# A change to a kernel

A Trainium2 kernel in raw Bass. Each change is traced through the code before it is run; then its result is given, and at the end why.

## The inputs

The reference program's inputs, by name, type and shape:

~~~text
x: float32 [64, 256, 257, 2]
L0_tok_sqrt_eig: float32 [1, 256, 257]
L0_tok_pct: float32 [257, 256, 256]
L0_attn_K: float32 [512, 512]
L0_attn_temperature: float32 [1]
L0_attn_bias: float32 [1]
L0_ffn_W: float32 [7, 160, 160]
L0_ffn_b: float32 [7, 160]
~~~

## The kernel

This version passes the check below. Parts that the changes do not touch are left out, as marked.

~~~python
from contextlib import ExitStack
import numpy as np
import concourse.bass as bass
from concourse import mybir
F32 = mybir.dt.float32
F32R = mybir.dt.float32r
U32 = mybir.dt.uint32
ACT = mybir.ActivationFunctionType
ALU = mybir.AluOpType
AX_X = mybir.AxisListType.X
P = 128
NB, NLAT, MMAX, NLON = 64, 256, 257, 512
TILES = NLAT // P
CH = NLON // P
# ... lines 15 to 18 left out
ROW = 40
OUT_LO, OUT_W = 128, 32
FAR = 1048576.0
HALF = NLON // 2
MID = 5
WCOLS = 3 * P + 224
TJ = 8
MAGIC = 12582912.0
def wait(eng, sem, value):
# ... lines 28 to 34 stand in the diff
        def sem(name):
            return ctx.enter_context(nc.semaphore(name))
        xg = sb("xg", [P, RING1, GM * 2, P])
        pg = sb("pg", [P, RING1, GM * 2, NLAT])
# ... lines 39 to 45 stand in the diff
        scaled = sem("s1_scaled")
# ... lines 47 to 52 stand in the diff
        @block.sync
        def _(sp):
            def load(g, b):
                sp.dma_start(xg[:, b], xs_in[:, bass.ds(g * GM * 2, GM * 2), :]).then_inc(loaded[b], 16)
                sp.dma_start(pg[:, b], pct_in[:, bass.ds(g * GM * 2, GM * 2), :]).then_inc(loaded[b], 16)
# ... lines 58 to 63 stand in the diff
                    load(g0 + b, b)
            sp.wait_ge(summed, GROUPS - RING1 + 1)
            sp.dma_start(xg[:, 0, 0:2], xs_in[:, GROUPS * GM * 2:, :]).then_inc(loaded[0], 16)
            sp.dma_start(pg[:, 0, 0:2], pct_in[:, GROUPS * GM * 2:, :]).then_inc(loaded[0], 16)
        @block.vector
        def _(dve):
            def scale(g, b):
                wait(dve, summed, g - 1)
                nc.vector.tensor_tensor(
                    cg[:, b % 2], xg[:, b], se_view(g), ALU.mult).then_inc(scaled, 1)
# ... lines 74 to 85 stand in the diff
                    scale(g0 + b, b)
            dve.wait_ge(loaded[0], 32 * (GROUPS // RING1 + 1))
            dve.wait_ge(summed, GROUPS - 1)
            nc.vector.tensor_tensor(
                cg[:, 0, 0:2], xg[:, 0, 0:2],
                se[:, GROUPS * GM * 2:].unsqueeze(2).to_broadcast([P, 2, P]), ALU.mult).then_inc(scaled, 1)
# ... lines 92 to 114 left out
        def _(act):
            def copy_out(g, b):
# ... lines 117 to 121 left out
                for j in range(4):
                    nc.scalar.copy(stage[:, b % 2, 2 * j:2 * j + 2, :],
                                   bank[(b % 2) * 4 + j][:, :, :]).then_inc(copied, 1)
                act.wait_ge(copied, g * 4 + 4)
                for c in range(2):
                    act.dma_start(spec[:, bass.ds(g * GM + c * NLAT, GM), :],
# ... lines 128 to 133 stand in the diff
            act.wait_ge(summed, GROUPS + 1)
            act.wait_ge(stored[0], 32 * (GROUPS // 2))
            nc.scalar.copy(stage[:, 0, 0, :], bank[0][:, 0, :]).then_inc(copied, 1)
            act.wait_ge(copied, GROUPS * 4 + 1)
            act.dma_start(spec[:, NLAT, :], stage[0:NB, 0, 0, :]).then_inc(stored[0], 16)
            act.wait_ge(stored[0], 32 * (GROUPS // 2) + 16)
            act.wait_ge(stored[1], 32 * (GROUPS // 2))
# ... lines 141 to 168 stand in the diff
        h = sb("h", [P, 4, TILES, NLON])
        xn = sb("xn", [P, 2, TILES, NLON])
        xnhi = sb("xnhi", [P, 4, TILES, NLON], F32R)
        xnlo = sb("xnlo", [P, 4, TILES, NLON], F32R)
        xThi = sb("xThi", [P, 2, CH, NLAT], F32R)
# ... lines 174 to 202 left out
        acc3 = sb("acc3", [P, 2, 3])
        pos = sb("pos", [P, 2, 3])
# ... lines 205 to 219 stand in the diff
        pe_dft = sem("pe_dft")
        pe_xT = sem("pe_xT")
# ... lines 222 to 225 left out
        pe_rank = sem("pe_rank")
# ... lines 227 to 230 left out
        act_tanh = sem("act_tanh")
# ... lines 232 to 234 left out
        act_pos = sem("act_pos")
# ... lines 236 to 259 left out
        pool_idx = sem("pool_idx")
        pool_rec = sem("pool_rec")
# ... lines 262 to 268 stand in the diff
            eng.nop(nofuse=True)
        def slots(eng, slot):
            for i in range(FIRST, LOOP[0]):
                slot(i, i % 4, lambda n: 0 <= n < NB)
            with eng.Fori(LOOP[0], LOOP[1] - 3, 4) as i0:
                for u in range(4):
                    slot(i0 + u, (LOOP[0] + u) % 4, lambda n: True)
            for i in range(LOOP[1], LAST + 1):
# ... lines 277 to 287 stand in the diff
            for n in range(4):
                load(n, n)
            def slot(i, k, has):
                if has(i + 6):
                    sp.wait_ge(pe_dft, (i + 2) * 2 + 2)
                    load(i + 6, (k + 2) % 4)
                if has(i - 2):
                    sp.wait_ge(act_out, (i - 2) * 2 + 2)
# ... lines 296 to 307 left out
        def _(pe):
# ... lines 309 to 332 left out
            def inverse_dft(n, k):
                pe.wait_ge(x_loaded[k], n * 4 + (16 - 4 * k))
                for t in range(TILES):
                    wait(pe, dve_h, (n - 1) * 4 + 2 * t + 2)
                    for q in range(2):
                        for c in range(2):
                            last = nc.tensor.matmul(ps_dft[t][:, q * HALF:(q + 1) * HALF],
                                                    xt[:, k, c * 2 + q, t * P:(t + 1) * P],
                                                    dft[:, c * 2 + q, :], start=(c == 0), stop=(c == 1))
                    last.then_inc(pe_dft, 1)
            def attend(n, k):
# ... lines 344 to 347 left out
                for t in range(TILES):
                    wait(pe, dve_h2, (n - 1) * 2 + t + 1)
                    product3(ps_av[t][:, :],
                             [(pThi[:, s, t * P:(t + 1) * P], pTlo[:, s, t * P:(t + 1) * P],
# ... lines 352 to 358 stand in the diff
            def x_T(n, k):
                pe.wait_ge(dve_xn, n * 2 + 2)
                wait(pe, dve_keylo, n * 2)
                wait(pe, act_keyhi, n * 2)
                for t in range(TILES):
                    for d in range(CH):
                        last = nc.tensor.transpose(ps_kx[t][:, d * P:(d + 1) * P],
                                                   xn[:, k % 2, t, d * P:(d + 1) * P], ident[:, :])
                    last.then_inc(pe_xT, 1)
            def logits(i, k):
# ... lines 369 to 375 stand in the diff
                                      xThi[:, k % 2, e, :], xTlo[:, k % 2, e, :]) for e in range(CH)])
                last.then_inc(pe_logit, 1)
# ... lines 378 to 398 stand in the diff
        def _(act):
            def slot(i, k, has):
                if has(i - 1):
                    act.wait_ge(pe_logit, i)
                    wait(act, pool_l, i - 1)
                    nc.scalar.activation(th[:, :, :], ps_l[:, :, :], ACT.Tanh,
                                         bias=bias[:, 0:1]).then_inc(act_tanh, 1)
# ... lines 406 to 408 left out
                    for t in range(TILES):
                        nc.scalar.activation(pr[:, t, :], lg[:, t, :], ACT.Exp, bias=nmx[:, t:t + 1],
                                             accum_out=ssum[:, (k + 1) % 2, t:t + 1]).then_inc(act_exp, 1)
                if has(i):
                    for b in range(2):
                        act.wait_ge(pe_key, i * 2 + b + 1)
# ... lines 415 to 420 stand in the diff
                    nc.scalar.copy(pThi[:, :, :], ps_pT[:, :, :]).then_inc(act_pThi, 1)
                if has(i + 1):
# ... lines 423 to 425 left out
                    nc.scalar.copy(xnhi[:, (k + 1) % 4], xn[:, (k + 1) % 2]).then_inc(act_xnhi, 1)
                if has(i - 2):
# ... lines 428 to 435 left out
                    for t in range(TILES):
                        nc.scalar.activation(o[:, k % 2, t], h2[:, k % 2, t], ACT.Identity,
                                             bias=sh2[:, k % 2, t:t + 1],
                                             scale=sc2[:, k % 2, t:t + 1]).then_inc(act_out, 1)
                if has(i + 2):
                    n = i + 2
                    for t in range(TILES):
# ... lines 443 to 453 stand in the diff
                        act.wait_ge(pe_xT, n * 2 + t + 1)
# ... lines 455 to 462 stand in the diff
            def slot(i, k, has):
                if has(i - 1):
# ... lines 465 to 546 left out
                if has(i + 1):
# ... lines 548 to 550 left out
                    nc.vector.tensor_tensor(xnlo[:, r4], xn[:, r2], xnhi[:, r4].bitcast(F32),
                                            ALU.subtract).then_inc(dve_xnlo, 1)
                    wait(dve, pe_logit, n - 1)
                    for t in range(TILES):
                        dve.wait_ge(act_xThi, n * 2 + t + 1)
                        nc.vector.tensor_tensor(xTlo[:, r2, :, t * P:(t + 1) * P],
                                                ps_kx[t][:, :].rearrange("p (d w) -> p d w", d=CH),
                                                xThi[:, r2, :, t * P:(t + 1) * P].bitcast(F32),
                                                ALU.subtract).then_inc(dve_xTlo, 1)
            nc.vector.memset(ones[:, :], 1.0).then_inc(consts_set, 1)
            nc.vector.memset(mhalf[:, :], -0.5).then_inc(consts_set, 1)
# ... lines 562 to 571 stand in the diff
            def slot(i, k, has):
                if has(i - 1):
                    pool.wait_ge(act_tanh, i)
                    wait(pool, act_exp, (i - 1) * 2)
                    nc.gpsimd.tensor_tensor(lg[:, :, :], th[:, :, :], band[:, :, :], ALU.add).then_inc(pool_l, 1)
                    pool.wait_ge(dve_max, i * 2)
                    settled(pool)
                    nc.gpsimd.tensor_scalar(nmx[:, :], mx[:, :], -1.0, None, ALU.mult).then_inc(pool_nmx, 1)
                if has(i - 2):
# ... lines 581 to 583 left out
                    nc.gpsimd.tensor_scalar(ve[:, 1, :], mv2[:, r2, :, 1], EPS, None, ALU.add).then_inc(pool_ve, 1)
# ... lines 585 to 626 left out
                if has(i - 2):
# ... lines 628 to 635 left out
                    nc.gpsimd.tensor_tensor(acc3[:, r2, 1:2], acc3[:, r2, 0:1], mask3[:, r2, 0:1],
                                            ALU.add).then_inc(pool_mask, 1)
                    pool.wait_ge(pool_mask, n * 4 + 3)
                    nc.gpsimd.tensor_tensor(acc3[:, r2, 2:3], acc3[:, r2, 1:2], mask3[:, r2, 1:2],
                                            ALU.add).then_inc(pool_mask, 1)
                    if not isinstance(n, int) or n + 1 < NB:
                        pool.wait_ge(pool_mask, n * 4 + 4)
                if has(i + 2):
                    n, r4 = i + 2, (k + 2) % 4
                    pool.wait_ge(dve_mv1, n * 2 + 2)
                    settled(pool)
                    nc.gpsimd.tensor_scalar(ve[:, 0, :], mv1[:, r4, :, 1], EPS, None, ALU.add).then_inc(pool_ve, 1)
# ... lines 648 to 678 stand in the diff
        xin = sb("xin", [64, TJ * P], F32R)
# ... lines 680 to 697 stand in the diff
        feat_part = sem("feat_part")
        feat_made = sem("feat_made")
        feat_T = sem("feat_T")
        xin_made = sem("xin_made")
        pe_layer = sem("pe_layer")
        act_relu = sem("act_relu")
# ... lines 704 to 747 stand in the diff
                nc.vector.tensor_copy(oph[:, :], r[:, :, 5]).then_inc(feat_part, 1)
                dve.wait_ge(feat_part, s * 2 + 2)
                f4 = feat[:, :, :].rearrange("p j (q w) -> p j q w", q=2)
                for at in (0, 4):
                    nc.vector.tensor_tensor(f4[:, :, :, at:at + 2], n16[:, :, :].rearrange("p j (b q) -> p j q b", q=2),
                                            v.rearrange("p j (b q) -> p j q b", q=2), ALU.subtract).then_inc(feat_made, 1)
                high = oph[:, :].bitcast(F32).unsqueeze(2).to_broadcast([P, TJ, 2])
                for at in (2, 6):
# ... lines 756 to 776 stand in the diff
                nc.vector.tensor_scalar(res[:, 2], res[:, 1], -MAGIC, 0.0, ALU.add, ALU.max).then_inc(dve_res, 1)
# ... lines 778 to 784 stand in the diff
                for q in range(2):
                    nc.vector.scalar_tensor_tensor(out=oc[:, :, q * 16:(q + 1) * 16], in0=hot[:, q * TJ:(q + 1) * TJ],
# ... lines 787 to 871 stand in the diff
                    nc.gpsimd.indirect_dma_start(
                        out=out_rows, out_offset=bass.IndirectOffsetOnAxis(ap=dest[:, j:j + 1], axis=0),
                        in_=oc[:, j, :], in_offset=None, bounds_check=NB * NLAT * (NLON // OUT_W) - 1,
# ... lines 875 to 890 stand in the diff
    dft = np.zeros((P, 4, HALF))
    for q in range(2):
        m = 2 * p + q
        angle = 2 * np.pi * np.mod(m * j, NLON) / NLON
        dft[:, q] = np.where(m == 0, 1.0, 2.0) * np.cos(angle)
        dft[:, 2 + q] = -2.0 * np.sin(angle)
    dft[0, 2] = np.cos(np.pi * j[0])
# ... lines 898 to 900 left out
    band = np.where(inside, 0.0, -10000.0).reshape(TILES, P, NLAT).transpose(1, 0, 2)
    w16 = np.tile(16.0 - np.arange(16), 4)[None, :].repeat(P, 0)
    row = (np.arange(TILES)[None, :] * P + np.arange(P)[:, None]) * 16.0 + OUT_LO // OUT_W
    tri = (np.arange(P)[:, None] < np.arange(P)[None, :])
    sel = np.zeros((64, 2))
    for at in (0, 32):
        sel[at:at + 4, 0] = 1.0
        sel[at + 4:at + 7, 1] = 1.0
    iota = np.arange(16)[None, :].repeat(P, 0)
    f = lambda a: np.ascontiguousarray(a, dtype=np.float32)
    return dict(dft=f(dft), band=f(band), w16=f(w16), row=f(row), tri=f(tri), ident=f(np.eye(P)),
                sel=f(sel), iota=f(iota))
def ffn_layout(W, b):
    T = W.transpose(0, 2, 1)
    W1 = np.zeros((64, 6, P), W.dtype)
# ... lines 916 to 920 left out
    Wm = np.zeros((P, MID, WCOLS), W.dtype)
    for w in range(MID):
        t = T[1 + w]
        Wm[:, w, 0:P] = t[0:P, 0:P]
        for g in range(4):
# ... lines 926 to 936 stand in the diff
    return dict(W1=W1, Wm=Wm, W7=W7, fb=fb)
def kernel(**inputs):
# ... lines 939 to 942 left out
    xs = x.reshape(NB, 2, P, MMAX, 2).transpose(2, 3, 1, 4, 0).reshape(P, MMAX * 2, P)
    pct = np.asarray(inputs["L0_tok_pct"]).reshape(MMAX, 2, P, NLAT).transpose(2, 0, 1, 3).reshape(P, MMAX * 2, NLAT)
    se = np.asarray(inputs["L0_tok_sqrt_eig"])[0].reshape(2, P, MMAX).transpose(1, 2, 0).reshape(P, MMAX * 2)
    K = np.asarray(inputs["L0_attn_K"]).reshape(CH, P, NLON).transpose(1, 0, 2)
    arrays = dict(xs=xs, pct=pct, se=se, K=K,
                  temp=np.asarray(inputs["L0_attn_temperature"]).reshape(1, 1),
# ... lines 949 to 959 left out
~~~

## The check

Each version is built for the chip and then run in the instruction-level simulator with its race detector on. The run must end, and the outputs must be finite and agree with the reference within bounds. A version can fail by a data race, a semaphore race, a deadlock, NaN or inf, wrong values, a read of memory that it has not written, or a refusal by the build. The simulator fills memory that was never written with NaN and refuses most reads of bytes that still belong to an earlier tile. The race detector takes semaphore waits and drains, with what follows from them, as order. Queue order serves between TensorE's matmuls and transposes, except in the row-tile case below; on another engine it does not order a compute instruction's write after an earlier compute instruction's read, whatever the distance. It also counts as data races, when nothing orders them, two engines on one PSUM bank and 32-partition quadrant, reads included; two matmuls from different row tiles of one tiling mode into one bank and quadrant; and two Pool instructions in which different Q7 cores both read or both write the same 16 partitions, the cores being counted from each operand's start partition. A wait on an engine's compute instruction covers its earlier compute instructions. Most reads of SBUF or PSUM bytes last written under another tensor's name are refused, padding included.

## Change 1, to the kernel above

~~~diff
--- before.py
+++ after.py
@@ -28,7 +28,29 @@
     if isinstance(value, int) and value <= 0:
         return
     eng.wait_ge(sem, value)
-def stage1_spectrum(nc, ctx0, xs_in, pct_in, se_in, spec, recs):
+class OnChip:
+    def __init__(self, nc, ctx):
+        def sb(name, shape, dt=F32):
+            return ctx.enter_context(nc.sbuf_tensor(name, shape, dt))
+        self.dft = sb("dft", [P, 4, HALF])
+        self.Khi = sb("Khi", [P, CH, NLON], F32R)
+        self.Klo = sb("Klo", [P, CH, NLON], F32R)
+        self.band = sb("band", [P, TILES, NLAT])
+        self.w16 = sb("w16", [P, 64])
+        self.tri = sb("tri", [P, P])
+        self.ident = sb("ident", [P, P])
+        self.temp = sb("temp", [P, 1])
+        self.bias = sb("bias", [P, 1])
+        self.rows = sb("rows", [P, TILES])
+        self.Whi = sb("Whi", [P, MID, WCOLS], F32R)
+        self.Wlo = sb("Wlo", [P, MID, WCOLS], F32R)
+        self.W1 = sb("W1", [64, 6, P], F32R)
+        self.W7 = sb("W7", [P, 8, 4])
+        self.fb = sb("fb", [P, 13])
+        self.sel = sb("sel", [64, 2])
+        self.iota = sb("iota", [P, 16])
+        self.count_i = sb("count_i", [P, 1], U32)
+def stage1_spectrum(nc, const, xs_in, pct_in, se_in, K_in, W1_in, Wm_in, others, spec, recs):
     with ExitStack() as ctx:
         def sb(name, shape, dt=F32):
             return ctx.enter_context(nc.sbuf_tensor(name, shape, dt))
@@ -39,7 +61,11 @@
         cg = sb("cg", [P, 2, GM * 2, P])
         se = sb("se", [P, MMAX * 2])
         stage = sb("stage", [P, 2, GM, NLAT])
-        rec0 = sb("rec0", [P, 32, ROW])
+        rec0 = sb("rec0", [P, 8, ROW])
+        Kf = sb("Kf", [P, CH, NLON])
+        Wf = sb("Wf", [P, MID, WCOLS])
+        W1f = sb("W1f", [64, 6, P])
+        W1h = sb("W1h", [64, 6, P], F32R)
         bank = [ctx.enter_context(nc.psum_tensor(f"s1b{i}", [P, 2, NLAT], F32)) for i in range(8)]
         se_loaded = sem("se_loaded")
         loaded = [sem(f"s1_loaded{i}") for i in range(RING1)]
@@ -47,6 +73,9 @@
         summed = sem("s1_summed")
         copied = sem("s1_copied")
         stored = [sem(f"s1_stored{i}") for i in range(2)]
+        const_loaded = sem("const_loaded")
+        const_hi = sem("const_hi")
+        const_lo = sem("const_lo")
         rec_filled = sem("rec_filled")
         rec_stored = sem("rec_stored")
         block = ctx.enter_context(nc.Block())
@@ -58,6 +87,9 @@
             sp.dma_start(se[:, :], se_in).then_inc(se_loaded, 16)
             for b in range(RING1):
                 load(b, b)
+                if b == 1:
+                    for dst, src in ((Kf[:, :, :], K_in), (Wf[:, :, :], Wm_in), (W1f[:, :, :], W1_in), *others):
+                        sp.dma_start(dst, src).then_inc(const_loaded, 16)
             with nc.sync.Fori(RING1, GROUPS - RING1 + 1, RING1) as g0:
                 for b in range(RING1):
                     sp.wait_ge(summed, g0 + (b - RING1 + 1))
@@ -74,12 +106,28 @@
             def se_view(g):
                 v = se[:, bass.ds(g * GM * 2, GM * 2)]
                 return v.unsqueeze(2).to_broadcast([P, GM * 2, P])
+            def split_weights():
+                dve.wait_ge(const_loaded, 16 * (3 + len(others)))
+                dve.wait_ge(const_hi, 3)
+                for lo, full, hi in ((const.Klo, Kf, const.Khi), (const.Wlo, Wf, const.Whi), (W1f, W1f, W1h)):
+                    nc.vector.tensor_tensor(lo[:, :, :], full[:, :, :], hi[:, :, :].bitcast(F32),
+                                            ALU.subtract).then_inc(const_lo, 1)
+                dve.wait_ge(const_lo, 3)
+                nc.vector.tensor_scalar(W1f[:, :, :], W1f[:, :, :], const.sel[:, 1:2], None, ALU.mult).then_inc(const_lo, 1)
+                dve.wait_ge(const_lo, 4)
+                nc.vector.scalar_tensor_tensor(
+                    out=const.W1[:, :, :].rearrange("p a b -> p (a b)"),
+                    in0=W1h[:, :, :].bitcast(F32).rearrange("p a b -> p (a b)"), scalar=const.sel[:, 0:1],
+                    in1=W1f[:, :, :].rearrange("p a b -> p (a b)"), op0=ALU.mult, op1=ALU.add).then_inc(const_lo, 1)
             nc.vector.memset(rec0[:, :, 1:ROW], 0.0).then_inc(rec_filled, 1)
             nc.vector.memset(rec0[:, :, 0:1], FAR).then_inc(rec_filled, 1)
             dve.wait_ge(se_loaded, 16)
             for b in range(RING1):
                 dve.wait_ge(loaded[b], 32)
                 scale(b, b)
+                if b == 1:
+                    split_weights()
+            dve.wait_ge(const_lo, 5)
             with nc.vector.Fori(RING1, GROUPS - RING1 + 1, RING1) as g0:
                 for b in range(RING1):
                     dve.wait_ge(loaded[b], g0 * (32 // RING1) + 32)
@@ -128,6 +176,10 @@
                                   stage[c * NB:(c + 1) * NB, b % 2]).then_inc(stored[b % 2], 16)
             for b in range(RING1):
                 copy_out(b, b)
+                if b == 0:
+                    act.wait_ge(const_loaded, 16 * (3 + len(others)))
+                    for hi, full in ((const.Khi, Kf), (const.Whi, Wf), (W1h, W1f)):
+                        nc.scalar.copy(hi[:, :, :], full[:, :, :]).then_inc(const_hi, 1)
             with nc.scalar.Fori(RING1, GROUPS - RING1 + 1, RING1) as g0:
                 for b in range(RING1):
                     copy_out(g0 + b, b)
@@ -141,28 +193,19 @@
         @block.gpsimd
         def _(pool):
             pool.wait_ge(rec_filled, 2)
-            view = recs.rearrange("(p q r) w -> p q r w", p=P, r=32)
-            for q in range(4):
+            view = recs.rearrange("(p q r) w -> p q r w", p=P, r=8)
+            for q in range(NB * NLAT // (P * 8)):
                 pool.dma_start(view[:, q], rec0[:, :, :]).then_inc(rec_stored, 16)
-            pool.wait_ge(rec_stored, 64)
-def stage2_blocks(nc, ctx0, K_in, temp_in, bias_in, dft_in, band_in, weight16_in, row_in, tri_in, ident_in,
-                  spec, recs, out, count_i):
+            pool.wait_ge(rec_stored, 16 * (NB * NLAT // (P * 8)))
+def stage2_blocks(nc, const, spec, recs, out):
     with ExitStack() as ctx:
         def sb(name, shape, dt=F32):
             return ctx.enter_context(nc.sbuf_tensor(name, shape, dt))
         def sem(name):
             return ctx.enter_context(nc.semaphore(name))
-        dft = sb("dft", [P, 4, HALF])
-        Kf = sb("Kf", [P, CH, NLON])
-        Khi = sb("Khi", [P, CH, NLON], F32R)
-        Klo = sb("Klo", [P, CH, NLON], F32R)
-        band = sb("band", [P, TILES, NLAT])
-        w16 = sb("w16", [P, 64])
-        tri = sb("tri", [P, P])
+        dft, Khi, Klo, band, w16 = const.dft, const.Khi, const.Klo, const.band, const.w16
+        tri, ident, temp, bias, rows = const.tri, const.ident, const.temp, const.bias, const.rows
         ones = sb("ones", [P, P])
-        ident = sb("ident", [P, P])
-        temp = sb("temp", [P, 1])
-        bias = sb("bias", [P, 1])
         mhalf = sb("mhalf", [P, TILES])
         xt = sb("xt", [P, 4, 4, NLAT])
         od = sb("od", [P, TILES, HALF])
@@ -205,15 +248,11 @@
         nom = sb("nom", [P, TILES])
         fidx = sb("fidx", [P, TILES])
         idx = sb("idx", [P, 4, TILES], U32)
-        rows = sb("rows", [P, TILES])
         ps_dft = [ctx.enter_context(nc.psum_tensor(f"ps_dft{i}", [P, NLON], F32)) for i in range(2)]
         ps_kx = [ctx.enter_context(nc.psum_tensor(f"ps_kx{i}", [P, NLON], F32)) for i in range(2)]
         ps_av = [ctx.enter_context(nc.psum_tensor(f"ps_av{i}", [P, NLON], F32)) for i in range(2)]
         ps_l = ctx.enter_context(nc.psum_tensor("ps_l", [P, TILES, NLAT], F32))
         ps_pT = ctx.enter_context(nc.psum_tensor("ps_pT", [P, TILES, NLAT], F32))
-        const_loaded = sem("const_loaded")
-        k_hi = sem("k_hi")
-        k_lo = sem("k_lo")
         consts_set = sem("consts_set")
         x_loaded = [sem(f"x_loaded{i}") for i in range(4)]
         out_stored = [sem(f"out_stored{i}") for i in range(2)]
@@ -262,7 +301,6 @@
         rec_sent = [sem(f"rec_sent{i}") for i in range(4)]
         cnt_stored = sem("cnt_stored")
         block = ctx.enter_context(nc.Block())
-        CONSTS = 11
         FIRST, LAST = -2, NB + 2
         LOOP = (7, NB - 5)
         def settled(eng):
@@ -277,11 +315,6 @@
                 slot(i, i % 4, lambda n: 0 <= n < NB)
         @block.sync
         def _(sp):
-            for dst, src in ((dft[:, :, :], dft_in), (Kf[:, :, :], K_in), (band[:, :, :], band_in),
-                             (w16[:, :], weight16_in), (tri[:, :], tri_in), (ident[:, :], ident_in),
-                             (temp[:, :], temp_in.to_broadcast([P, 1])), (bias[:, :], bias_in.to_broadcast([P, 1])),
-                             (rows[:, :], row_in)):
-                sp.dma_start(dst, src).then_inc(const_loaded, 16)
             def load(n, k):
                 sp.dma_start(xt[:, k].rearrange("p (h q) w -> p h (q w)", h=2),
                              spec[n].rearrange("(h p q) w -> p h (q w)", h=2, q=2)).then_inc(x_loaded[k], 16)
@@ -352,7 +385,7 @@
                                xnhi[:, k, s, :], xnlo[:, k, s, :]) for s in range(TILES)]).then_inc(pe_av, 1)
             def rank(n, k):
                 pe.wait_ge(pool_mask, n * 4 + 4)
-                pe.wait_ge(act_tanh, n + 2 if not isinstance(n, int) else min(n + 2, NB))
+                pe.wait_ge(act_tanh, n + 3 if not isinstance(n, int) else min(n + 3, NB))
                 nc.tensor.matmul(ps_l[:, 0, 0:3], tri[:, :], mask3[:, k % 2, :], start=True, stop=False)
                 nc.tensor.matmul(ps_l[:, 0, 0:3], ones[:, :], acc3[:, k % 2, :],
                                  start=False, stop=True).then_inc(pe_rank, 1)
@@ -369,7 +402,7 @@
                 pe.wait_ge(dve_keylo, i * 2 + 2)
                 pe.wait_ge(act_keyhi, i * 2 + 2)
                 wait(pe, act_tanh, i)
-                wait(pe, act_pos, i - 1)
+                wait(pe, act_pos, i - 2)
                 for t in range(TILES):
                     last = product3(ps_l[:, t, :],
                                     [(keyhi[:, e, t * P:(t + 1) * P], keylo[:, e, t * P:(t + 1) * P],
@@ -378,21 +411,18 @@
             def slot(i, k, has):
                 if has(i):
                     keys(i, k)
+                if has(i - 3):
+                    rank(i - 3, (k + 1) % 4)
                 if has(i - 1):
                     probs_T(i - 1)
                 if has(i + 2):
                     inverse_dft(i + 2, (k + 2) % 4)
                 if has(i - 1):
                     attend(i - 1, (k + 3) % 4)
-                if has(i - 2):
-                    rank(i - 2, (k + 2) % 4)
                 if has(i + 1):
                     x_T(i + 1, (k + 1) % 4)
                 if has(i):
                     logits(i, k)
-            pe.wait_ge(const_loaded, 16 * 9)
-            pe.wait_ge(k_hi, 1)
-            pe.wait_ge(k_lo, 1)
             pe.wait_ge(consts_set, 4)
             slots(nc.tensor, slot)
         @block.scalar
@@ -415,6 +445,11 @@
                         wait(act, pe_logit, i)
                         nc.scalar.copy(keyhi[:, 2 * b:2 * b + 2, :].rearrange("p e w -> p (e w)"),
                                        ps_kx[b][:, :]).then_inc(act_keyhi, 1)
+                if has(i - 3):
+                    n = i - 3
+                    act.wait_ge(pe_rank, n + 1)
+                    wait(act, pool_idx, (n - 1) * 3)
+                    nc.scalar.copy(pos[:, (k + 1) % 2, :], ps_l[:, 0, 0:3]).then_inc(act_pos, 1)
                 if has(i - 1):
                     act.wait_ge(pe_pT, i)
                     wait(act, pe_av, (i - 1) * 2)
@@ -443,11 +478,6 @@
                         act.wait_ge(pe_dft, n * 2 + t + 1)
                         wait(act, dve_h, (n - 1) * 4 + 2 * t + 2)
                         nc.scalar.copy(od[:, t, :], ps_dft[t][:, HALF:NLON]).then_inc(act_od, 1)
-                if has(i - 2):
-                    n = i - 2
-                    act.wait_ge(pe_rank, n + 1)
-                    wait(act, pool_idx, (n - 1) * 3)
-                    nc.scalar.copy(pos[:, k % 2, :], ps_l[:, 0, 0:3]).then_inc(act_pos, 1)
                 if has(i + 1):
                     n = i + 1
                     for t in range(TILES):
@@ -455,8 +485,6 @@
                         wait(act, pe_logit, n - 1)
                         nc.scalar.copy(xThi[:, (k + 1) % 2, :, t * P:(t + 1) * P],
                                        ps_kx[t][:, :].rearrange("p (d w) -> p d w", d=CH)).then_inc(act_xThi, 1)
-            act.wait_ge(const_loaded, 16 * 9)
-            nc.scalar.copy(Khi[:, :, :], Kf[:, :, :]).then_inc(k_hi, 1)
             slots(nc.scalar, slot)
         @block.vector
         def _(dve):
@@ -562,10 +590,6 @@
             nc.vector.memset(mask3[:, :, :], 0.0).then_inc(consts_set, 1)
             nc.vector.memset(acc3[:, :, :], 0.0).then_inc(consts_set, 1)
             nc.vector.memset(rec[:, :, :, :], 0.0).then_inc(consts_set, 1)
-            dve.wait_ge(const_loaded, 16 * 9)
-            dve.wait_ge(k_hi, 1)
-            nc.vector.tensor_tensor(Klo[:, :, :], Kf[:, :, :], Khi[:, :, :].bitcast(F32),
-                                    ALU.subtract).then_inc(k_lo, 1)
             slots(nc.vector, slot)
         @block.gpsimd
         def _(pool):
@@ -648,31 +672,19 @@
                     pool.wait_ge(pool_ve, (max(n - 3, 0) if isinstance(n, int) else n - 3) + n + 1)
                     wait(pool, dve_xn, (n - 3) * 2)
                     nc.gpsimd.tensor_tensor(rstd1[:, r4, :], ve[:, 0, :], mhalf[:, :], ALU.pow).then_inc(pool_rstd1, 1)
-            pool.wait_ge(const_loaded, 16 * 9)
             pool.wait_ge(consts_set, 5)
             slots(nc.gpsimd, slot)
             for r in range(4):
                 pool.wait_ge(rec_sent[r], 32 * (NB // 4))
-            nc.gpsimd.tensor_copy(count_i[:, :], pos[:, (NB - 1) % 2, 2:3])
-def stage3_ffn(nc, W1_in, Wm_in, W7_in, bias_in, sel_in, iota_in, ident_in, recs, out, count_i):
+            nc.gpsimd.tensor_copy(const.count_i[:, :], pos[:, (NB - 1) % 2, 2:3])
+def stage3_ffn(nc, const, recs, out):
     with ExitStack() as ctx:
         def sb(name, shape, dt=F32):
             return ctx.enter_context(nc.sbuf_tensor(name, shape, dt))
         def sem(name):
             return ctx.enter_context(nc.semaphore(name))
-        W1f = sb("W1f", [64, 6, P])
-        W1h = sb("W1h", [64, 6, P], F32R)
-        W1l = sb("W1l", [64, 6, P])
-        W1 = sb("W1", [64, 6, P], F32R)
-        Wf = sb("Wf", [P, MID, WCOLS])
-        Whi = sb("Whi", [P, MID, WCOLS], F32R)
-        Wlo = sb("Wlo", [P, MID, WCOLS], F32R)
-        W7 = sb("W7", [P, 5])
-        fb = sb("fb", [P, 13])
-        sel = sb("sel", [64, 2])
-        iota = sb("iota", [P, 16])
-        ident = sb("ident3", [P, P])
-        rt = sb("rt", [P, 1, TJ, ROW])
+        Whi, Wlo, W1, W7, fb, ident = const.Whi, const.Wlo, const.W1, const.W7, const.fb, const.ident
+        rt = sb("rt", [P, 2, TJ, ROW])
         n16 = sb("n16", [P, TJ, 4])
         oph = sb("oph", [P, TJ], F32R)
         feat = sb("feat", [P, TJ, 64])
@@ -680,18 +692,15 @@
         act_f = sb("act_f", [P, 2, 5, 512])
         act_hi = sb("act_hi", [P, 2, 5, 512], F32R)
         act_lo = sb("act_lo", [P, 2, 5, 512], F32R)
+        y4 = sb("y4", [4, 512])
         res = sb("res", [P, 4, 2 * TJ])
         hot = sb("hot", [P, 2 * TJ, 16])
         oc = sb("oc", [P, TJ, OUT_W])
         dest = sb("dest", [P, TJ], U32)
         ps_main = [ctx.enter_context(nc.psum_tensor(f"ps_main{i}", [P, 512], F32)) for i in range(5)]
         ps_x = [ctx.enter_context(nc.psum_tensor(f"ps_x{i}", [P, 512], F32)) for i in range(2)]
-        ps_y = ctx.enter_context(nc.psum_tensor("ps_y", [P, 2 * TJ], F32))
-        w_loaded = sem("w_loaded")
-        w_hi = sem("w_hi")
-        w_lo = sem("w_lo")
-        w1_lo = sem("w1_lo")
-        feat_zero = sem("feat_zero")
+        ps_y = ctx.enter_context(nc.psum_tensor("ps_y", [4, 512], F32))
+        start = sem("ffn_start")
         rec_loaded = sem("rec_loaded")
         rec_used = sem("rec_used")
         oc_free = sem("oc_free")
@@ -704,44 +713,42 @@
         dve_relu = sem("dve_relu")
         dve_relo = sem("dve_relo")
         pe_y = sem("pe_y")
+        act_y = sem("act_y")
+        pe_yT = sem("pe_yT")
         dve_res = sem("dve_res")
         dve_hot = sem("dve_hot")
         scattered = sem("scattered")
         block = ctx.enter_context(nc.Block())
         LAYERS = MID + 1
-        order = (0, 1, 2, 3, 4)
-        def steps(eng, body):
-            count = eng.value_load(count_i[0:1, 0:1], min_val=0, max_val=NB * NLAT)
-            with eng.Fori(0, NB * NLAT // (TJ * P)) as s:
-                with eng.If(count > s * (TJ * P)):
-                    body(s)
+        TOK = TJ * P
+        STEPS = NB * NLAT // TOK
+        def steps(eng, ahead, body):
+            count = eng.value_load(const.count_i[0:1, 0:1], min_val=0, max_val=NB * NLAT)
+            with eng.If(count > 0):
+                ahead()
+            with eng.Fori(0, STEPS, 2) as s0:
+                for u in range(2):
+                    s = s0 + u
+                    with eng.If(count > s * TOK):
+                        body(s, u, lambda: eng.If(count > (s + 1) * TOK))
         @block.sync
         def _(sp):
-            for dst, src in ((W1f[:, :, :], W1_in), (Wf[:, :, :], Wm_in), (W7[:, :], W7_in), (fb[:, :], bias_in),
-                             (sel[:, :], sel_in), (iota[:, :], iota_in), (ident[:, :], ident_in)):
-                sp.dma_start(dst, src).then_inc(w_loaded, 16)
-            def body(s):
-                sp.wait_ge(rec_used, s + 1)
-                sp.dma_start(rt[:, 0], recs[bass.ds(s * (TJ * P), TJ * P), :]
+            def load(s, u):
+                sp.dma_start(rt[:, u], recs[bass.ds(s * TOK, TOK), :]
                              .rearrange("(p j) w -> p j w", p=P)).then_inc(rec_loaded, 16)
-            steps(nc.sync, body)
+            def load_in_range(s, u):
+                load(nc.s_assert_within(s, 0, STEPS - 1), u)
+            def body(s, u, coming):
+                with coming():
+                    sp.wait_ge(rec_used, s + 1)
+                    sp.nop(nofuse=True)
+                    load_in_range(s + 1, 1 - u)
+            sp.wait_ge(start, 2)
+            steps(nc.sync, lambda: load(0, 0), body)
         @block.vector
         def _(dve):
-            nc.vector.memset(feat[:, :, :], 0.0).then_inc(feat_zero, 1)
-            nc.vector.memset(rt[:, 0], 0.0).then_inc(rec_used, 1)
-            dve.wait_ge(w_loaded, 16 * 7)
-            dve.wait_ge(w_hi, 2)
-            nc.vector.tensor_tensor(Wlo[:, :, :], Wf[:, :, :], Whi[:, :, :].bitcast(F32), ALU.subtract).then_inc(w_lo, 1)
-            nc.vector.tensor_tensor(W1l[:, :, :], W1f[:, :, :], W1h[:, :, :].bitcast(F32), ALU.subtract).then_inc(w1_lo, 1)
-            dve.wait_ge(w1_lo, 1)
-            nc.vector.tensor_scalar(W1l[:, :, :], W1l[:, :, :], sel[:, 1:2], None, ALU.mult).then_inc(w1_lo, 1)
-            dve.wait_ge(w1_lo, 2)
-            nc.vector.scalar_tensor_tensor(
-                out=W1[:, :, :].rearrange("p a b -> p (a b)"), in0=W1h[:, :, :].bitcast(F32).rearrange("p a b -> p (a b)"),
-                scalar=sel[:, 0:1], in1=W1l[:, :, :].rearrange("p a b -> p (a b)"), op0=ALU.mult, op1=ALU.add).then_inc(w_lo, 1)
-            dve.wait_ge(feat_zero, 1)
-            def body(s):
-                r = rt[:, 0]
+            def features(s, u):
+                r = rt[:, u]
                 v = r[:, :, 1:5]
                 dve.wait_ge(rec_loaded, s * 16 + 16)
                 nc.vector.tensor_scalar(n16[:, :, :], v, 0.0, 16.0, ALU.is_gt, ALU.mult).then_inc(feat_part, 1)
@@ -756,21 +763,25 @@
                     nc.vector.tensor_copy(f4[:, :, :, at], high).then_inc(feat_made, 1)
                 nc.vector.tensor_tensor(f4[:, :, :, 3], r[:, :, 5].unsqueeze(2).to_broadcast([P, TJ, 2]), high,
                                         ALU.subtract).then_inc(feat_made, 1)
-                for L in range(LAYERS):
-                    for i, g in enumerate(order):
-                        done = s * (5 * LAYERS) + (5 * L + i + 1)
-                        dve.wait_ge(pe_layer, done)
-                        if L < LAYERS - 1:
-                            dve.wait_ge(act_relu, s * (5 * MID) + (5 * L + i + 1))
-                        col = (L if g < 4 else 6 + L)
-                        nc.vector.tensor_scalar(act_f[:, L % 2, g], ps_main[g][:, :], fb[:, col:col + 1], 0.0,
-                                                ALU.add, ALU.max).then_inc(dve_relu, 1)
-                        if L < LAYERS - 1:
-                            dve.wait_ge(dve_relu, done)
-                            nc.vector.tensor_tensor(act_lo[:, L % 2, g], act_f[:, L % 2, g],
-                                                    act_hi[:, L % 2, g].bitcast(F32), ALU.subtract).then_inc(dve_relo, 1)
-                dve.wait_ge(pe_y, s + 1)
-                nc.vector.tensor_scalar(res[:, 0], ps_y[:, :], fb[:, 12:13], -1.0, ALU.add, ALU.max).then_inc(dve_res, 1)
+            def relu(s, L):
+                for g in range(5):
+                    done = s * (5 * LAYERS) + (5 * L + g + 1)
+                    dve.wait_ge(pe_layer, done)
+                    if L < LAYERS - 1:
+                        dve.wait_ge(act_relu, s * (5 * MID) + (5 * L + g + 1))
+                    col = (L if g < 4 else 6 + L)
+                    nc.vector.tensor_scalar(act_f[:, L % 2, g], ps_main[g][:, :], fb[:, col:col + 1], 0.0,
+                                            ALU.add, ALU.max).then_inc(dve_relu, 1)
+                    if L < LAYERS - 1:
+                        dve.wait_ge(dve_relu, done)
+                        nc.vector.tensor_tensor(act_lo[:, L % 2, g], act_f[:, L % 2, g],
+                                                act_hi[:, L % 2, g].bitcast(F32), ALU.subtract).then_inc(dve_relo, 1)
+            def results(s, u):
+                r = rt[:, u]
+                dve.wait_ge(pe_yT, s + 1)
+                nc.vector.tensor_scalar(res[:, 0].rearrange("p (q a c) -> p q a c", q=2, a=2),
+                                        ps_x[0][:, 0:2 * TJ].rearrange("p (c q a) -> p q a c", q=2, a=2),
+                                        fb[:, 12:13], -1.0, ALU.add, ALU.max).then_inc(dve_res, 1)
                 dve.wait_ge(dve_res, s * 4 + 1)
                 nc.vector.tensor_scalar(res[:, 1], res[:, 0], 16.0, MAGIC, ALU.min, ALU.add).then_inc(dve_res, 1)
                 dve.wait_ge(dve_res, s * 4 + 2)
@@ -778,7 +789,7 @@
                 dve.wait_ge(dve_res, s * 4 + 3)
                 nc.vector.tensor_scalar(res[:, 3], res[:, 2], 15.0, None, ALU.min).then_inc(dve_res, 1)
                 dve.wait_ge(dve_res, s * 4 + 4)
-                nc.vector.tensor_tensor(hot[:, :, :], iota[:, :].unsqueeze(1).to_broadcast([P, 2 * TJ, 16]),
+                nc.vector.tensor_tensor(hot[:, :, :], const.iota[:, :].unsqueeze(1).to_broadcast([P, 2 * TJ, 16]),
                                         res[:, 3].unsqueeze(2).to_broadcast([P, 2 * TJ, 16]), ALU.is_equal).then_inc(dve_hot, 1)
                 dve.wait_ge(dve_hot, s + 1)
                 dve.wait_ge(oc_free, s + 1)
@@ -787,85 +798,119 @@
                                                    scalar=2.0, in1=r[:, :, 8 + q * 16:24 + q * 16],
                                                    op0=ALU.mult, op1=ALU.add)
                 nc.vector.tensor_copy(dest[:, :], r[:, :, 0]).then_inc(rec_used, 1)
-            steps(nc.vector, body)
+            def first():
+                features(0, 0)
+                relu(0, 0)
+            def body(s, u, coming):
+                relu(s, 1)
+                with coming():
+                    features(s + 1, 1 - u)
+                for L in range(2, LAYERS):
+                    relu(s, L)
+                with coming():
+                    relu(s + 1, 0)
+                results(s, u)
+            nc.vector.memset(feat[:, :, :], 0.0).then_inc(start, 1)
+            nc.vector.memset(rt[:, :, :, :], 0.0).then_inc(rec_used, 1)
+            nc.vector.memset(res[:, :, :], 0.0).then_inc(start, 1)
+            dve.wait_ge(start, 2)
+            steps(nc.vector, first, body)
         @block.scalar
         def _(act):
-            act.wait_ge(w_loaded, 16 * 7)
-            nc.scalar.copy(Whi[:, :, :], Wf[:, :, :]).then_inc(w_hi, 1)
-            nc.scalar.copy(W1h[:, :, :], W1f[:, :, :]).then_inc(w_hi, 1)
-            def body(s):
+            def round_in(s):
                 act.wait_ge(feat_T, s + 1)
                 for a in range(2):
                     nc.scalar.copy(xin[:, a * 512:(a + 1) * 512], ps_x[a][0:64, :]).then_inc(xin_made, 1)
-                for L in range(LAYERS - 1):
-                    for i, g in enumerate(order):
-                        act.wait_ge(pe_layer, s * (5 * LAYERS) + (5 * L + i + 1))
-                        col = (L if g < 4 else 6 + L)
-                        nc.scalar.activation(act_hi[:, L % 2, g], ps_main[g][:, :], ACT.Relu,
-                                             bias=fb[:, col:col + 1]).then_inc(act_relu, 1)
-            steps(nc.scalar, body)
+            def relu(s, L):
+                for g in range(5):
+                    act.wait_ge(pe_layer, s * (5 * LAYERS) + (5 * L + g + 1))
+                    col = (L if g < 4 else 6 + L)
+                    nc.scalar.activation(act_hi[:, L % 2, g], ps_main[g][:, :], ACT.Relu,
+                                         bias=fb[:, col:col + 1]).then_inc(act_relu, 1)
+            def first():
+                round_in(0)
+                relu(0, 0)
+            def body(s, u, coming):
+                for L in range(1, LAYERS - 1):
+                    relu(s, L)
+                with coming():
+                    round_in(s + 1)
+                    relu(s + 1, 0)
+                act.wait_ge(pe_y, s + 1)
+                nc.scalar.copy(y4[:, :], ps_y[:, :]).then_inc(act_y, 1)
+            steps(nc.scalar, first, body)
         @block.tensor
         def _(pe):
-            pe.wait_ge(w_loaded, 16 * 7)
-            pe.wait_ge(w_lo, 2)
-            def body(s):
+            def features_T(s):
                 pe.wait_ge(feat_made, s * 5 + 5)
                 pe.nop(nofuse=True)
                 for j in range(TJ):
                     last = nc.tensor.transpose(ps_x[j // 4][0:64, (j % 4) * P:(j % 4 + 1) * P], feat[:, j, :], ident[:, :])
                 last.then_inc(feat_T, 1)
+            def first_layer(s):
                 pe.wait_ge(xin_made, s * 2 + 2)
                 for g in range(4):
+                    wait(pe, dve_relu, s * (5 * LAYERS) - 4 + g)
                     nc.tensor.matmul(ps_main[g][:, :], W1[:, g // 2, :], xin[:, (g % 2) * 512:(g % 2 + 1) * 512],
                                      start=True, stop=True).then_inc(pe_layer, 1)
+                wait(pe, dve_relu, s * (5 * LAYERS))
                 for g in range(4):
                     last = nc.tensor.matmul(ps_main[4][:, :], W1[:, 2 + g, :], xin[:, (g % 2) * 512:(g % 2 + 1) * 512],
                                             start=(g == 0), stop=(g == 3))
                 last.then_inc(pe_layer, 1)
+            def layer(s, L):
+                src = (L - 1) % 2
+                def ready(g):
+                    pe.wait_ge(dve_relo, s * (5 * MID) + (5 * (L - 1) + g + 1))
+                def product(out_ap, lo, hi, cols, g, start, stop):
+                    w = L - 1
+                    nc.tensor.matmul(out_ap, Whi[lo:hi, w, cols], act_hi[lo:hi, src, g], start=start, stop=False)
+                    nc.tensor.matmul(out_ap, Whi[lo:hi, w, cols], act_lo[lo:hi, src, g], start=False, stop=False)
+                    return nc.tensor.matmul(out_ap, Wlo[lo:hi, w, cols], act_hi[lo:hi, src, g], start=False, stop=stop)
+                def main(g):
+                    ready(g)
+                    product(ps_main[g][:, :], 0, P, slice(0, P), g, True, False)
+                def rest(g):
+                    product(ps_main[g][:, :], 32 * g, 32 * g + 32, slice(P, 2 * P), 4, False, True).then_inc(pe_layer, 1)
+                for g in range(4):
+                    main(g)
+                ready(4)
+                for g in range(4):
+                    rest(g)
+                for g in range(4):
+                    at = 2 * P + 96 - 32 * g
+                    product(ps_main[4][:, :], 0, P, slice(at, at + P), g, g == 0, False)
+                product(ps_main[4][:, :], 0, P, slice(2 * P + 224, 3 * P + 224), 4, False, True).then_inc(pe_layer, 1)
+            def last_layer(s):
+                pe.wait_ge(dve_relu, s * (5 * LAYERS) + 5 * LAYERS)
+                for g in range(5):
+                    last = nc.tensor.matmul(ps_y[:, :], W7[:, g, :], act_f[:, (LAYERS - 1) % 2, g],
+                                            start=(g == 0), stop=(g == 4))
+                last.then_inc(pe_y, 1)
+            def results_T(s):
+                pe.wait_ge(act_y, s + 1)
+                for c in range(4):
+                    last = nc.tensor.matmul(ps_x[0][:, c * 4:c * 4 + 4], y4[:, c * P:(c + 1) * P], ident[0:4, 0:4],
+                                            start=True, stop=True)
+                last.then_inc(pe_yT, 1)
+            def first():
+                features_T(0)
+                first_layer(0)
+            def body(s, u, coming):
                 for L in range(1, LAYERS):
-                    src = (L - 1) % 2
-                    def ready(i):
-                        pe.wait_ge(dve_relo, s * (5 * MID) + (5 * (L - 1) + i + 1))
-                    def product(out_ap, lo, hi, cols, g, start, stop):
-                        w = L - 1
-                        nc.tensor.matmul(out_ap, Whi[lo:hi, w, cols], act_hi[lo:hi, src, g], start=start, stop=False)
-                        nc.tensor.matmul(out_ap, Whi[lo:hi, w, cols], act_lo[lo:hi, src, g], start=False, stop=False)
-                        return nc.tensor.matmul(out_ap, Wlo[lo:hi, w, cols], act_hi[lo:hi, src, g], start=False, stop=stop)
-                    def main(g):
-                        ready(g)
-                        product(ps_main[g][:, :], 0, P, slice(0, P), g, True, False)
-                    def rest(g):
-                        product(ps_main[g][:, :], 32 * g, 32 * g + 32, slice(P, 2 * P), 4, False, True).then_inc(pe_layer, 1)
-                    main(0)
-                    main(1)
-                    main(2)
-                    ready(4)
-                    rest(0)
-                    rest(1)
-                    rest(2)
-                    main(3)
-                    rest(3)
-                    for g in range(4):
-                        at = 2 * P + 96 - 32 * g
-                        product(ps_main[4][:, :], 0, P, slice(at, at + P), g, g == 0, False)
-                    product(ps_main[4][:, :], 0, P, slice(2 * P + 224, 3 * P + 224), 4, False, True).then_inc(pe_layer, 1)
-                pe.wait_ge(dve_relu, s * (5 * LAYERS) + 5 * LAYERS)
-                for q in range(2):
-                    for j in range(TJ):
-                        g = q * 2 + j // 4
-                        c = slice((j % 4) * P, (j % 4 + 1) * P)
-                        a = (LAYERS - 1) % 2
-                        nc.tensor.matmul(ps_y[:, q * TJ + j:q * TJ + j + 1], act_f[:, a, g, c], W7[:, 0:1],
-                                         start=True, stop=False)
-                        last = nc.tensor.matmul(ps_y[:, q * TJ + j:q * TJ + j + 1], act_f[:, a, 4, c], W7[:, 1 + g:2 + g],
-                                                start=False, stop=True)
-                last.then_inc(pe_y, 1)
-            steps(nc.tensor, body)
+                    layer(s, L)
+                    if L == LAYERS - 2:
+                        with coming():
+                            features_T(s + 1)
+                with coming():
+                    first_layer(s + 1)
+                last_layer(s)
+                results_T(s)
+            steps(nc.tensor, first, body)
         @block.gpsimd
         def _(pool):
-            nc.gpsimd.memset(oc[:, :, :], 0.0).then_inc(oc_free, 1)
             out_rows = out.rearrange("n k (g w) -> (n k g) w", w=OUT_W)
-            def body(s):
+            def body(s, u, coming):
                 pool.wait_ge(rec_used, s + 2)
                 pool.nop(nofuse=True)
                 for j in range(TJ):
@@ -875,16 +920,21 @@
                         oob_is_err=False).then_inc(scattered, 16)
                 pool.wait_ge(scattered, s * (16 * TJ) + 16 * TJ)
                 pool.sem_inc(oc_free, 1)
-            steps(nc.gpsimd, body)
+            nc.gpsimd.memset(oc[:, :, :], 0.0).then_inc(oc_free, 1)
+            steps(nc.gpsimd, lambda: pool.nop(), body)
 def build(nc, xs, pct, se, K, temp, bias, W1, Wm, W7, fb, dft, band, w16, row, tri, ident, sel, iota, out):
     ctx = ExitStack()
     with ctx:
         spec = nc.dram_tensor("spec", (NB, 2 * NLAT, NLAT), F32, kind="Internal").ap()
         recs = nc.dram_tensor("recs", (NB * NLAT, ROW), F32, kind="Internal").ap()
-        count_i = ctx.enter_context(nc.sbuf_tensor("count_i", [P, 1], U32))
-        stage1_spectrum(nc, ctx, xs, pct, se, spec, recs)
-        stage2_blocks(nc, ctx, K, temp, bias, dft, band, w16, row, tri, ident, spec, recs, out, count_i)
-        stage3_ffn(nc, W1, Wm, W7, fb, sel, iota, ident, recs, out, count_i)
+        const = OnChip(nc, ctx)
+        others = [(const.dft[:, :, :], dft), (const.band[:, :, :], band), (const.w16[:, :], w16), (const.tri[:, :], tri),
+                  (const.ident[:, :], ident), (const.temp[:, :], temp.to_broadcast([P, 1])),
+                  (const.bias[:, :], bias.to_broadcast([P, 1])), (const.rows[:, :], row), (const.W7[:, :, :], W7),
+                  (const.fb[:, :], fb), (const.sel[:, :], sel), (const.iota[:, :], iota)]
+        stage1_spectrum(nc, const, xs, pct, se, K, W1, Wm, others, spec, recs)
+        stage2_blocks(nc, const, spec, recs, out)
+        stage3_ffn(nc, const, recs, out)
 def constants():
     p = np.arange(P)[:, None].astype(np.float64)
     j = np.arange(HALF)[None, :].astype(np.float64)
@@ -926,11 +976,11 @@
             Wm[32 * g:32 * g + 32, w, P:2 * P] = t[P:, 0:P]
             Wm[32 * g:32 * g + 32, w, 2 * P + 224 + 32 * g:2 * P + 256 + 32 * g] = t[P:, P:]
         Wm[:, w, 2 * P + 96:2 * P + 128] = t[0:P, P:]
-    W7 = np.zeros((P, 5), W.dtype)
-    W7[:, 0] = T[6, 0:P, 2]
+    W7 = np.zeros((P, 8, 4), W.dtype)
     fb = np.zeros((P, 13), b.dtype)
     for g in range(4):
-        W7[32 * g:32 * g + 32, 1 + g] = T[6, P:, 2]
+        W7[:, g, g] = T[6, 0:P, 2]
+        W7[32 * g:32 * g + 32, 4, g] = T[6, P:, 2]
         fb[32 * g:32 * g + 32, 6:12] = b[0:6, P:].T
     fb[:, 0:6] = b[0:6, 0:P].T
     fb[:, 12] = b[6, 2]
~~~

### Trace

1. Hunks in order.
 - `OnChip`: constants in SBUF for the whole kernel.
 - Stage 1: `rec0` cut to 8 rows; adds `Kf`, `Wf`, `W1f`, `W1h` and `const_loaded`, `const_hi`, `const_lo`. SP loads 15 constants after ring slot 1, DVE runs `split_weights`, ACT makes the high parts, Pool writes `recs` in 16 DMAs.
 - Stage 2: constants and their waits go. `rank` moves from n = i-2 late in the slot to n = i-3 after `keys`; the ACT copy to `pos` moves likewise; the `act_tanh` and `act_pos` waits shift by one.
 - Stage 3: `rt` gets two buffers, new `y4`, `ps_y` becomes [4, 512], new `start`, `act_y`, `pe_yT`. The loop is software-pipelined with `first`, `body` and `coming`. `W7` is [P, 8, 4].

2. Stage 1 space. GM is 8, since `stage` takes `2 * j:2 * j + 2` for four j. RING1 is in left-out lines; 4 is the demanding plausible case. `xg` 32768 + `pg` 65536 + `cg` 16384 + `se` 2056 + `stage` 16384 + `rec0` 1280 + `Kf` 8192 + `Wf` 12160 + `W1f` 3072 + `W1h` 3072 = 160904. `OnChip`: 4096 + 16384 + 2048 + 256 + 1024 + 16 + 24320 + 3072 + 128 + 52 + 8 + 64 + 4 = 51472. The total is 212376 against the 208 KiB (212992) that the Trainium skill's SBUF page gives as usable. Rounding odd sizes up to 32 bytes adds 168 at most. It fits, with a few hundred bytes spare.

3. Does the constant split lock up or race? `others` has 12 entries, so 15 DMAs give 240, and both waits ask for `16 * (3 + len(others))` = 240, the full total. ACT reaches its copies after `copy_out(0, 0)`, which needs only group 0; DVE has already issued `scale(0, 0)` and `scale(1, 1)`. ACT therefore advances, `const_hi` becomes 3 and DVE continues. The in-place `W1f` subtraction follows `dve.wait_ge(const_hi, 3)`, so ACT's read is over. The chain 3, 4, 5 on `const_lo` orders the rest. No cycle here.

4. `recs` fill: 16384 rows / (128 * 8) = 16 DMAs, and the final wait is 16 * 16 = 256. Every row gets the same content, so the new view changes nothing.

5. Stage 2 `rank`. In slot i it writes `ps_l[:, 0, 0:3]` with n = i-3. `act_tanh >= n + 3` = i is the tanh of logits(i-1), the bank's last reader. `logits(i)` waits `act_pos >= i - 2`, which is the copy of n = i-3. At the tail, n = 63 runs in slot 66 = LAST and `min(n + 3, NB)` caps at 64. Indices: (i-3) % 4 = (k+1) % 4 and `pos[:, (k + 1) % 2]` agree. The mask of n = i-3 is made by Pool in slot i-1, so PE waits on nothing from its own future. Pool's use of `pos` and the reuse guard on `mask3` lie in left-out lines; no guess is made at them.

6. Stage 3, PE against DVE and ACT. Body s on PE: layers 1..4, `features_T(s+1)`, layer 5, `first_layer(s+1)`, `last_layer(s)`, `results_T(s)`. DVE makes features(s+1) after relu(s,1), before PE needs them. ACT rounds `xin` after relu(s,4). `first_layer(s+1)` waits `dve_relu` 30(s+1)-4+g = 30s+26+g, the layer-5 relu of group g, so `ps_main[g]` has been read. No cycle.

7. `ps_x[0]` is shared. `results_T(s)` writes it after `features_T(s+1)`; in between, `first_layer(s+1)` waits `xin_made`, so ACT has read both halves. The next transposes wait for features(s+2), which DVE issues after results(s) has read the bank. `y4`: ACT's next write waits `pe_y`, and PE's earlier `results_T` precedes that in its queue. Column c*4+g and the rearranged `res[:, 0]` give j = a*4+c, g = 2q+a, matching `W7[:, g, g]`.

8. `act_hi[0]` and `act_lo[0]` are last read by layer(s,5), ahead of first_layer(s+1) on PE, whose `pe_layer` gates the rewrites. `act_f[1]` is rewritten by relu(s+1,1) after results(s) waited `pe_yT`. Both closed.

9. Record loads. `load` increments one semaphore for both buffers: `.then_inc(rec_loaded, 16)`. How many can be in flight? SP first runs `ahead`, load(0, 0). Then body(0): when count > 1024 it does `sp.wait_ge(rec_used, s + 1)`, that is 1. That 1 comes from `nc.vector.memset(rt[:, :, :, :], 0.0).then_inc(rec_used, 1)`, already covered by `sp.wait_ge(start, 2)`. So load(1, 1) goes out right behind load(0, 0), with nothing waiting on the latter's completion.

10. The reader: features(0, 0) does `dve.wait_ge(rec_loaded, s * 16 + 16)`, that is 16. Two DMAs, 16 each, can both be counting towards 32. The DMA page of the Trainium skill says that with two DMAs in flight on one semaphore such a wait can pass early on the later one's partial completions, and that one queue does not order completions. The wait for 16 can therefore be met by load(1)'s increments while part of `rt[:, 0]` has not landed. No other line orders load(0) before the read.

11. Is it confined to the first trip? For s = 1, load(2) waits `rec_used >= 2`, raised at the end of results(0). DVE ran features(1) before that, after `rec_loaded >= 32`. So later trips have one load outstanding. Trip 0 alone is open, provided the record count exceeds 1024 of a possible 16384; the count comes from the data, and the two-step pipeline is built for more.

12. The replaced body had one load outstanding, because its `rec_used` wait at s covered the step before. By contrast, `loaded[b]` and `x_loaded[k]` have one semaphore per slot. Other new waits: `feat_part`, `dve_res` and `dve_hot` come from DVE alone, and `oc_free` is ordered by Pool's `rec_used` wait.

13. Weighing: spaces, shapes, banks and the pipeline close on printed lines. The fault met first is the wait on `rec_loaded` for 16, which increments of two unordered loads can satisfy; the read of `rt[:, 0]` it should guard is a data race by consequence. The detector is expected to name the semaphore first. The forecast is a semaphore race at the start of stage 3; a count of at most 1024, or a detector treating one queue's loads as ordered, would let it pass.

Verdict before the run: it fails with a semaphore race (chance of passing: 17 in 100).

### Result

The version failed with a semaphore race.

~~~text
SemaphoreRace: DVE (I-6268) waits for semaphore $170 rec_loaded >= 16, which can be met by SP (I-6186) (incremented it to 16) and also by SP (I-6215) (incremented it to 32): on hardware the wait may pass after either.
~~~

## Trying a fix

Step 10 of the trace found it: DVE's `rec_loaded >= 16` in `features(0, 0)` can be met by either SP load, counted to 16 or 32. The repair needs one semaphore per `rt` buffer, which keeps load(1, 1) early; waiting out load(0, 0) first would give up that overlap.

~~~diff
--- before.py
+++ after.py
@@ -702,5 +702,5 @@
         ps_y = ctx.enter_context(nc.psum_tensor("ps_y", [4, 512], F32))
         start = sem("ffn_start")
-        rec_loaded = sem("rec_loaded")
+        rec_loaded = [sem(f"rec_loaded{i}") for i in range(2)]
         rec_used = sem("rec_used")
         oc_free = sem("oc_free")
@@ -736,5 +736,5 @@
             def load(s, u):
                 sp.dma_start(rt[:, u], recs[bass.ds(s * TOK, TOK), :]
-                             .rearrange("(p j) w -> p j w", p=P)).then_inc(rec_loaded, 16)
+                             .rearrange("(p j) w -> p j w", p=P)).then_inc(rec_loaded[u], 16)
             def load_in_range(s, u):
                 load(nc.s_assert_within(s, 0, STEPS - 1), u)
@@ -751,5 +751,5 @@
                 r = rt[:, u]
                 v = r[:, :, 1:5]
-                dve.wait_ge(rec_loaded, s * 16 + 16)
+                dve.wait_ge(rec_loaded[u], s * 8 + (16 - 8 * u))
                 nc.vector.tensor_scalar(n16[:, :, :], v, 0.0, 16.0, ALU.is_gt, ALU.mult).then_inc(feat_part, 1)
                 nc.vector.tensor_copy(oph[:, :], r[:, :, 5]).then_inc(feat_part, 1)
~~~

For steps 0, 1, 2, 3 the waits ask 16, 16, 32, 32 on alternating semaphores. Each reload of a buffer follows `rec_used`, raised after the earlier wait on that buffer's semaphore, so no uncounted increment can meet it. One more semaphore is the only new resource. A second fault hidden in stage 3, or wrong values, remains possible; the printed reuse orders for `hot`, `y4`, `feat` and `ps_x` close, so a pass is likely. Chance of passing: 86 in 100.

The patched version passed the check.

The pass confirms that one semaphore per `rt` buffer removes the reported race, and that the recounted waits neither lock up nor let wrong values through in the simulator; the patched version was not run on a chip. It is a cure and gives up no overlap, only one more semaphore. Another place to mend was SP, waiting for load 0 before `load(1, 1)`, at the price of that early load. The declaration, increment and wait were tested together, as they must be.

## Why change 1 failed

The rule is that an increment which a wait does not count must be ordered after the wait or after the increments that it does count; queue order between two loads, whose packets may be spread over engines, supplies neither.

In the old body `sp.wait_ge(rec_used, s + 1)` asked, from the second step on, for the previous step's final `tensor_copy`, issued after DVE had waited for that load; one load was in flight.

A chip can be harmed (not run): the Trainium skill's DMA page says two in-flight DMAs sharing a semaphore can let a wait pass before the earlier one has landed, and reports stale partitions seen on trn2. DVE could read part of `rt[:, 0]` stale.

The trace in hindsight. The forecast was right. Steps 9 and 10 decided it, and step 11 rightly confines it to the first trip. Step 2 assumed RING1 = 4, whose value is not printed; on that value its sums recount to 160904, 51472 and 212376. Step 5 left Pool's use of `pos` and the `mask3` guard open, and step 3 leans on `copy_out`, part of which is left out. Step 13 therefore says too much when it lets spaces, shapes, banks and the pipeline "close on printed lines"; of the spaces, only stage 1's was summed. Step 12 wrongly calls the waits on `feat_part`, `dve_res`, `dve_hot` and `oc_free` new; the change keeps those waits and their counts. The result settles two doubts of step 13: the second load was reached, and the detector does not take the loads of one queue as ordered. The failing run shows nothing by itself about later stage 3 steps, but the patched version keeps them and passes the check.

To carry over. When a loop is changed to prefetch into a second buffer, check whether two loads can both be in flight on one DMA semaphore, counting what an initial memset already grants. Where a wait counts only the earlier load, order the later load after that wait or after the earlier load's increments, or give each buffer its own semaphore and recount the waits.
